# A change to a kernel

A Trainium2 kernel in raw Bass. Each change is traced through the code before it is run; then its result is given, and at the end why.

## The inputs

From the reference program:

~~~python
kernel_name = 'mk_dlrm_tower_d1_rec_r8_782db6'
~~~

The reference program's inputs, by name, type and shape:

~~~text
dense_ctx: float32 [2048, 16]
ids: int32 [2048, 32]
tbl_0: float32 [125000, 64]
tbl_1: float32 [1000, 64]
tbl_2: float32 [1000, 64]
tbl_3: float32 [1250, 64]
tbl_4: float32 [12500, 64]
tbl_5: float32 [1000, 64]
tbl_6: float32 [1250, 64]
tbl_7: float32 [12500, 64]
tbl_8: float32 [1250, 64]
tbl_9: float32 [1000, 64]
tbl_10: float32 [12500, 64]
tbl_11: float32 [1250, 64]
tbl_12: float32 [125000, 64]
tbl_13: float32 [125000, 64]
tbl_14: float32 [12500, 64]
tbl_15: float32 [12500, 64]
tbl_16: float32 [1000, 64]
tbl_17: float32 [12500, 64]
tbl_18: float32 [1000, 64]
tbl_19: float32 [1250, 64]
tbl_20: float32 [1000, 64]
tbl_21: float32 [12500, 64]
tbl_22: float32 [12500, 64]
tbl_23: float32 [1250, 64]
tbl_24: float32 [1000, 64]
tbl_25: float32 [1250, 64]
tbl_26: float32 [1000, 64]
tbl_27: float32 [1000, 64]
tbl_28: float32 [1000, 64]
tbl_29: float32 [1250, 64]
tbl_30: float32 [1000, 64]
tbl_31: float32 [1250, 64]
W_top1: float32 [544, 512]
b_top1: float32 [512]
W_top2: float32 [512, 256]
b_top2: float32 [256]
W_top3: float32 [256, 1]
L0_rec_kernels: float32 [496, 64, 64]
~~~

## The kernel

This version passes the check below. Lines that stand in the diff are not repeated here, as marked.

~~~python
from contextlib import ExitStack
import concourse.bass as bass
# ... lines 3 to 92 stand in the diff
            return ctx.enter_context(nc.sbuf_tensor(name, shape, dt))
        def pb(name, shape, dt=fp32):
# ... lines 95 to 173 stand in the diff
            nc.gpsimd.memset(ident[:], 0.0).then_inc(zeroed, 1)
# ... lines 175 to 469 stand in the diff
    from concourse.bass_utils import run_bass_kernel_spmd
# ... lines 471 to 495 stand in the diff
        "w3": np.ascontiguousarray(np.asarray(inputs["W_top3"]).reshape(H2 // P, P).T),
    }
    for f in range(F):
        arrays[f"tbl_{f}"] = np.ascontiguousarray(inputs[f"tbl_{f}"])
    nc = bacc.Bacc("TRN2", target_bir_lowering=False, num_devices=1)
    aps = {name: nc.dram_tensor(f"in_{name}", a.shape, mybir.dt.from_np(a.dtype), kind="ExternalInput").ap()
           for name, a in arrays.items()}
    out = nc.dram_tensor("out_y", (1, B), mybir.dt.float32, kind="ExternalOutput").ap()
    dlrm_tower(nc, aps["ids"], [aps[f"tbl_{f}"] for f in range(F)], aps["kmat"], aps["dense_t"],
               aps["w1"], aps["b1"], aps["w2"], aps["b2"], aps["w3"], out)
    r = run_bass_kernel_spmd(nc, [{f"in_{n}": a for n, a in arrays.items()}], core_ids=[0])
    return np.asarray(r.results[0]["out_y"]).reshape(B, 1)
~~~

## The check

Each version is built for the chip and then run in the instruction-level simulator with its race detector on. The run must end, and the outputs must be finite and agree with the reference within bounds. A version can fail by a data race, a semaphore race, a deadlock, NaN or inf, wrong values, a read of memory that it has not written, or a refusal by the build. The simulator fills memory that was never written with NaN and refuses most reads of bytes that still belong to an earlier tile.

## Change 1, to the kernel above

~~~diff
--- before.py
+++ after.py
@@ -3,90 +3,65 @@
 from concourse import mybir
 B, F, D = 2048, 32, 64
 DENSE, H1, H2 = 16, 512, 256
-HALVES = 2
-HB = B // HALVES
-NB = 512
-CH = HB // NB
-TILES = HB // 128
+P = 128
+NQ = 4
+QB = B // NQ
+TILES = QB // P
 STAGES = F // 2
+GATHERS = 2 * TILES
+GR = 4
+PR = 7
 MR = 3
-PR = 5
-P = 128
 def pair_index(i, j):
     return i * F - i * (i + 1) // 2 + j - i - 1
-def make_slots():
-    slots = []
-    for s in range(F):
-        i = F - 1 - s
-        if s % 2 == 0:
-            slots.append((s, None))
-        slots += [(s, m) for m in range(F // 2 - 1, (i + 1) // 2 - 1, -1)]
-    return slots
-SLOTS = make_slots()
-NS = len(SLOTS)
-UNITS = [(s, m) for s, m in SLOTS if m is not None]
-NU = len(UNITS)
-UNIT_OF = {}
-SLOT_OF = []
-for _k, (_s, _m) in enumerate(SLOTS):
-    if _m is not None:
-        UNIT_OF[_k] = len(SLOT_OF)
-        SLOT_OF.append(_k)
-FIRST = [[t for t, _ in SLOTS].index(s) for s in range(F)]
-UNITS_UPTO = [sum(1 for s, _ in UNITS if s <= t) for t in range(F)]
-BLOCK = 32
-BLOCKS = (NS + BLOCK - 1) // BLOCK
-ZROWS = 2 * NS
-ZIN = ZROWS + DENSE
-KC = (ZIN + P - 1) // P
-KLAST = ZIN - (KC - 1) * P
-KB = 4
-KBATCH = NU // KB
-KLEAD = 2
-KLOAD = 3
-REDUCES = NS // 2
-def block_size(b):
-    return min(BLOCK, NS - b * BLOCK)
-def first(S):
-    return S // F * NS + FIRST[S % F]
-AHEAD = 2
-TRANSPOSE_AT = {}
-STAGE_SLOT = {}
-for _G in range(AHEAD, HALVES * STAGES):
-    _k = min(first(2 * _G - 1), 12 * _G - 21) if _G < STAGES else NS - 94 + 18 * (_G - STAGES)
-    STAGE_SLOT[_G] = _k
-    for _c in range(CH):
-        TRANSPOSE_AT.setdefault(_k + _c, []).append((_G, _c))
-SPLIT_AT, STACK_AT = {}, {}
-for _G in range(AHEAD, HALVES * STAGES):
-    _k = min(max(STAGE_SLOT[_G] + 3, first(2 * _G - 3)), first(2 * _G) - 1)
-    SPLIT_AT.setdefault(_k, []).append(_G)
-    STACK_AT.setdefault(min(_k + 2, first(2 * _G)), []).append(2 * _G)
-    STACK_AT.setdefault(max(min(_k + 2, first(2 * _G)), first(2 * _G - 2)), []).append(2 * _G + 1)
-GATHERS = 2 * TILES
-GATHER_AT = {}
-for _G in range(AHEAD, HALVES * STAGES):
-    for _n in range(GATHERS):
-        _k = STAGE_SLOT[_G - 2] + CH if _G - 2 >= AHEAD else 0
-        GATHER_AT.setdefault(_k + (_n if _G >= STAGES else 0), []).append((_G, _n))
-POOL_K = 42
-def k_batches(h, k, lead):
-    if k not in UNIT_OF or UNIT_OF[k] % KB:
-        return ()
-    g = h * KBATCH + UNIT_OF[k] // KB + lead
-    return (g,) if g < HALVES * KBATCH else ()
-def units_upto(S):
-    return S // F * NU + UNITS_UPTO[S % F]
-def reduces_of_unit(g):
-    return (g // NU * NS + SLOT_OF[g % NU]) // 2 + 1
-def z_row(k, t):
-    b, kk = divmod(k, BLOCK)
-    return b * 2 * BLOCK + (kk % 2) * block_size(b) + 2 * (kk // 2) + t
+DOUBLES = []
+FIRST = []
+for _a in range(STAGES):
+    FIRST.append(len(DOUBLES))
+    DOUBLES += [(_a, _a, _m, _m) for _m in range(_a)]
+    if _a % 2:
+        DOUBLES.append((_a - 1, _a, _a - 1, _a))
+ND = len(DOUBLES)
+GROUP = 4
+NG = ND // GROUP
+QUADS = ND // 2
+BATCH = [[("u", 2 * g), ("u", 2 * g + 1)] for g in range(NG)]
+for _s, _g in enumerate((19, 22, 27, 29)):
+    BATCH[_g].append(("s", _s))
+BLOCK_ENDS = [1, 9, 17, 24, 31]
+BLOCK_OF = [sum(g > e for e in BLOCK_ENDS) for g in range(NG)]
+NB = len(BLOCK_ENDS)
+ROW = {}
+for _b in range(NB):
+    _all = [x for g in range(NG) if BLOCK_OF[g] == _b for x in BATCH[g]]
+    assert len(_all) <= 16
+    for _n, _x in enumerate(_all):
+        ROW[_x] = (_b, _n, len(_all))
+DENSE_ROW = 16
+SUMS_UPTO = [sum(1 for h in range(g + 1) for k, _ in BATCH[h] if k == "s") for g in range(NG)]
+K_LOADS = [4, 4, 8] + [16] * 7
+K_OF = [n for n, size in enumerate(K_LOADS) for _ in range(size)]
+BEFORE, AFTER = {}, {}
+for _a in range(STAGES):
+    _g = 0 if _a < 3 else FIRST[_a] // GROUP - (_a > 5)
+    BEFORE.setdefault((0, _g), []).append(("x", 0, _a))
+for _q in range(1, NQ):
+    for _n in range(H1 // P):
+        AFTER.setdefault((_q, 1 + 2 * _n), []).append(("h1", _q - 1, _n))
+    for _n in range(H2 // P):
+        AFTER.setdefault((_q, 9 + 2 * _n), []).append(("h2", _q - 1, _n))
+    AFTER.setdefault((_q, 13), []).append(("y", _q - 1, 0))
+    for _a in range(STAGES):
+        _g = (19 if _q == 1 else 32 * (_q - 1) + 10) + 7 * _a // 5
+        AFTER.setdefault(divmod(_g, NG), []).append(("x", _q, _a))
+ORDER = [e for q in range(NQ) for g in range(NG) for e in BEFORE.get((q, g), []) + AFTER.get((q, g), [])]
+PLACE = {e: n for n, e in enumerate(ORDER)}
+def z_slot(q, b):
+    return NB if b == 0 and q % 2 else b
 def dlrm_tower(nc, ids, tables, kmat, dense_t, w1, b1, w2, b2, w3, out):
-    fp32, fp32r, i32 = mybir.dt.float32, mybir.dt.float32r, mybir.dt.int32
+    fp32, i32 = mybir.dt.float32, mybir.dt.int32
     ALU = mybir.AluOpType
     ACT = mybir.ActivationFunctionType
-    z_dram = nc.dram_tensor("z_scratch", (ZROWS, B), fp32).ap()
     ctx = ExitStack()
     with ctx:
         def sb(name, shape, dt=fp32):
@@ -95,79 +70,51 @@
             return ctx.enter_context(nc.psum_tensor(name, shape, dt))
         def sem(name):
             return ctx.enter_context(nc.semaphore(name))
-        x_t = sb("x_t", [P, HALVES, STAGES, HB])
-        idx = sb("idx", [P, HALVES, F * TILES], i32)
-        gathered = sb("gathered", [P, 2, TILES, 2, D])
-        x_high = sb("x_high", [P, HB], fp32r)
-        x_low = sb("x_low", [P, HB], fp32r)
-        x_split = sb("x_split", [P, 4, HB], fp32r)
-        k_raw = sb("k_raw", [P, 2, KB * P])
-        k_high = sb("k_high", [P, 4, KB * P], fp32r)
-        k_low = sb("k_low", [P, 4, KB * P], fp32r)
-        prod = sb("prod", [P, PR, HB])
-        z_out = sb("z_out", [P, 2, NB])
+        k_sb = sb("k_sb", [P, ND, P])
+        x_t = sb("x_t", [P, 2, STAGES, QB])
+        gathered = sb("gathered", [P, GR, TILES, 2, D])
+        prod = sb("prod", [P, PR, 2, QB])
+        z_sb = sb("z_sb", [P, NB + 1, QB])
+        w1_sb = sb("w1_sb", [P, NB, H1])
+        w2_sb = sb("w2_sb", [P, H1 // P, H2])
+        h1_sb = sb("h1_sb", [P, H1 // P, QB])
+        h2_sb = sb("h2_sb", [P, H2 // P, QB])
+        y_sb = sb("y_sb", [1, QB])
+        idx = sb("idx", [P, NQ * F * TILES], i32)
         ident = sb("ident", [P, P])
-        sel = sb("sel", [P, 2 * BLOCK - 2])
+        sel = sb("sel", [P, 62])
         b1_sb = sb("b1_sb", [P, H1 // P])
         b2_sb = sb("b2_sb", [P, H2 // P])
         w3_sb = sb("w3_sb", [P, H2 // P])
-        room = x_t[:, 0, :, :].rearrange("p a b -> p (a b)")
-        at = [0]
-        def take(n):
-            at[0] += n
-            assert at[0] <= STAGES * HB
-            return room[:, at[0] - n:at[0]]
-        w1_sb = take(KC * H1).rearrange("p (k n) -> p k n", k=KC)
-        w2_sb = take(H1 // P * H2).rearrange("p (k n) -> p k n", k=H1 // P)
-        z_sb = take(2 * KC * NB).rearrange("p (r k n) -> p r k n", r=2, k=KC)
-        h1_sb = take(2 * (H1 // P) * NB).rearrange("p (r k n) -> p r k n", r=2, k=H1 // P)
-        h2_sb = take(2 * (H2 // P) * NB).rearrange("p (r k n) -> p r k n", r=2, k=H2 // P)
-        y_sb = gathered[0:1, :, :, :, :].rearrange("p a t f d -> p (a t f d)")[:, 0:B]
-        m_ps = pb("m_ps", [P, MR, HB])
-        acc = pb("acc", [P, NB])
-        tr = pb("tr", [P, NB])
+        m_ps = pb("m_ps", [P, MR, 2, QB])
+        acc = pb("acc", [P, QB])
+        tr = pb("tr", [P, QB])
+        zeroed = sem("zeroed")
         consts_ready = sem("consts_ready")
-        zeroed = sem("zeroed")
         sel_zeroed = sem("sel_zeroed")
         idx_loaded = sem("idx_loaded")
-        stage_gathered = [sem(f"stage_gathered{r}") for r in range(2)]
-        transposed = sem("transposed")
-        xt_ready = sem("xt_ready")
-        split_loaded = [sem(f"split_loaded{r}") for r in range(4)]
-        x_high_ready = sem("x_high_ready")
-        x_ready = sem("x_ready")
-        k_loaded = [sem(f"k_loaded{r}") for r in range(2)]
-        k_high_ready = sem("k_high_ready")
-        k_ready = sem("k_ready")
-        k_ready_pool = sem("k_ready_pool")
+        k_loaded = [sem(f"k_loaded{n}") for n in range(len(K_LOADS))]
+        small_loaded = sem("small_loaded")
+        weights_loaded = sem("weights_loaded")
+        dense_loaded = sem("dense_loaded")
+        stage_gathered = [sem(f"stage_gathered{r}") for r in range(GR)]
+        tr_filled = sem("tr_filled")
+        tr_kept = sem("tr_kept")
         unit_done = sem("unit_done")
         prod_ready = sem("prod_ready")
         reduced = sem("reduced")
-        z_ready = sem("z_ready")
-        z_stored = [sem(f"z_stored{r}") for r in range(2)]
-        small_loaded = sem("small_loaded")
-        weights_loaded = sem("weights_loaded")
-        z_loaded = [sem(f"z_loaded{r}") for r in range(2)]
+        summed = sem("summed")
+        z_kept = sem("z_kept")
+        h1_summed = sem("h1_summed")
         h1_ready = sem("h1_ready")
+        h2_summed = sem("h2_summed")
         h2_ready = sem("h2_ready")
         y_summed = sem("y_summed")
         y_ready = sem("y_ready")
         y_stored = sem("y_stored")
-        MLP = B // NB
-        STORES = [len(range(r, BLOCKS, 2)) for r in range(2)]
-        h1_summed = sem("h1_summed")
-        h2_summed = sem("h2_summed")
-        def h1_ps(c, n):
-            return m_ps[:, n // 2, (n % 2) * NB:(n % 2 + 1) * NB]
-        def h2_ps(c, n):
-            return m_ps[:, 2, n * NB:(n + 1) * NB]
-        def y_ps(c):
-            return tr[0:1, :]
-        def wait_k(engine, g):
-            if g < POOL_K:
-                engine.wait_ge(k_ready, g + 1)
-            else:
-                engine.wait_ge(k_ready_pool, g - POOL_K + 1)
+        LAST = NQ - 1
+        def place(what, q, n):
+            return PLACE[what, q, n] + 1
         block = ctx.enter_context(nc.Block())
         @block.gpsimd
         def _(pool):
@@ -175,295 +122,211 @@
             pool.wait_ge(zeroed, 1)
             nc.gpsimd.affine_select(out=ident[:], in_=ident[:], compare_op=ALU.not_equal, fill=1.0,
                                     base=0, pattern=[[-1, P]], channel_multiplier=1).then_inc(consts_ready, 1)
-            pool.dma_start(idx[:], ids.rearrange("h p n -> p h n")).then_inc(idx_loaded, 16)
             pool.wait_ge(idx_loaded, 16)
-            def gather(G, n):
-                h, a = divmod(G, STAGES)
-                t, f = divmod(n, 2)
-                if n == 0 and G >= 2:
-                    pool.wait_ge(transposed, (G - 1) * CH)
-                col = (2 * a + f) * TILES + t
-                nc.gpsimd.indirect_dma_start(
-                    out=gathered[:, a % 2, t, f, :], out_offset=None, in_=tables[2 * (STAGES - 1 - a) + f],
-                    in_offset=bass.IndirectOffsetOnAxis(ap=idx[:, h, col:col + 1], axis=0),
-                ).then_inc(stage_gathered[a % 2], 16)
-            def split_k(g):
-                pool.wait_ge(k_high_ready, g + 1)
-                nc.gpsimd.tensor_tensor(k_low[:, g % 4, :], k_raw[:, g % 2, :],
-                                        k_high[:, g % 4, :].bitcast(fp32), ALU.subtract).then_inc(k_ready_pool, 1)
-            for G in range(AHEAD):
+            for G in range(NQ * STAGES):
+                q, a = divmod(G, STAGES)
+                if G >= GR:
+                    pool.wait_ge(tr_filled, place("x", *divmod(G - GR, STAGES)))
                 for n in range(GATHERS):
-                    gather(G, n)
-            for h in range(HALVES):
-                for k in range(NS):
-                    for g in k_batches(h, k, KLEAD):
-                        if g >= POOL_K:
-                            split_k(g)
-                    for G, n in GATHER_AT.get(h * NS + k, ()):
-                        gather(G, n)
+                    t, f = divmod(n, 2)
+                    col = ((q * STAGES + a) * 2 + f) * TILES + t
+                    nc.gpsimd.indirect_dma_start(
+                        out=gathered[:, G % GR, t, f, :], out_offset=None, in_=tables[2 * (STAGES - 1 - a) + f],
+                        in_offset=bass.IndirectOffsetOnAxis(ap=idx[:, col:col + 1], axis=0),
+                    ).then_inc(stage_gathered[G % GR], 16)
         @block.sync
         def _(sp):
+            sp.dma_start(idx[:], ids).then_inc(idx_loaded, 16)
+            at = 0
+            for n, size in enumerate(K_LOADS):
+                sp.dma_start(k_sb[:, at:at + size, :], kmat[:, at * P:(at + size) * P].rearrange("p (d n) -> p d n", n=P)).then_inc(k_loaded[n], 16)
+                at += size
             sp.dma_start(b1_sb[:], b1).then_inc(small_loaded, 16)
             sp.dma_start(b2_sb[:], b2).then_inc(small_loaded, 16)
             sp.dma_start(w3_sb[:], w3).then_inc(small_loaded, 16)
-            def load_weights():
-                sp.wait_ge(x_ready, STAGES)
-                sp.wait_ge(reduced, REDUCES)
-                sp.wait_ge(prod_ready, NU)
-                sp.dma_start(w1_sb[:, 0:KC - 1, :], w1[0:(KC - 1) * P, :].rearrange("(k p) n -> p k n", p=P)).then_inc(weights_loaded, 16)
-                sp.dma_start(w1_sb[0:KLAST, KC - 1, :], w1[(KC - 1) * P:ZIN, :]).then_inc(weights_loaded, 16)
-                sp.dma_start(w2_sb, w2.rearrange("(k p) n -> p k n", p=P)).then_inc(weights_loaded, 16)
-            def load_z(c):
-                if c >= 2:
-                    sp.wait_ge(h1_summed, (c - 1) * (H1 // P))
-                if c % CH == 0:
-                    for r in range(2):
-                        sp.wait_ge(z_stored[r], (c // CH + 1) * STORES[r] * 64)
-                cols = slice(c * NB, (c + 1) * NB)
-                sp.dma_start(z_sb[:, c % 2, 0:KC - 1, :],
-                             z_dram[0:(KC - 1) * P, cols].rearrange("(k p) n -> p k n", p=P)).then_inc(z_loaded[c % 2], 16)
-                sp.dma_start(z_sb[0:KLAST - DENSE, c % 2, KC - 1, :], z_dram[(KC - 1) * P:ZROWS, cols]).then_inc(z_loaded[c % 2], 16)
-                sp.dma_start(z_sb[KLAST - DENSE:KLAST, c % 2, KC - 1, :], dense_t[:, cols]).then_inc(z_loaded[c % 2], 16)
-            for h in range(HALVES):
-                def load_k(g):
-                    if g >= 2:
-                        wait_k(sp, g - 2)
-                    kb = g % KBATCH
-                    for half in range(2):
-                        sp.dma_start(k_raw[half * D:half * D + D, g % 2, :],
-                                     kmat[:, kb * KB * P:(kb + 1) * KB * P]).then_inc(k_loaded[g % 2], 16)
-                def stack_x(S):
-                    a, lo, r = S // 2, (F - 1 - S) % 2 * D, S % 4
-                    if S >= 4:
-                        sp.wait_ge(unit_done, units_upto(S - 4))
-                    sp.wait_ge(x_ready, a + 1)
-                    sp.dma_start(x_split[0:D, r, :].bitcast(fp32), x_high[lo:lo + D, :].bitcast(fp32)).then_inc(split_loaded[r], 16)
-                    sp.dma_start(x_split[D:P, r, :].bitcast(fp32), x_low[lo:lo + D, :].bitcast(fp32)).then_inc(split_loaded[r], 16)
-                def store_z(b):
-                    sp.wait_ge(z_ready, h * BLOCKS + b + 1)
-                    n = block_size(b)
-                    for g in range(4):
-                        row = b * 2 * BLOCK + (g // 2) * n
-                        col = h * HB + (g % 2) * NB
-                        sp.dma_start(z_dram[row:row + n, col:col + NB],
-                                     z_out[g * BLOCK:g * BLOCK + n, b % 2, :]).then_inc(z_stored[b % 2], 16)
-                if h == 0:
-                    for kb in range(KLOAD):
-                        load_k(kb)
-                    for S in range(2 * AHEAD):
-                        stack_x(S)
-                for k in range(NS):
-                    if h and k == NS // 2:
-                        load_weights()
-                        load_z(0)
-                        load_z(1)
-                    for S in STACK_AT.get(h * NS + k, ()):
-                        stack_x(S)
-                    for g in k_batches(h, k, KLOAD):
-                        load_k(g)
-                    if k % BLOCK == 6 and k > BLOCK:
-                        store_z(k // BLOCK - 1)
-                store_z(BLOCKS - 1)
-            for c in range(2, MLP):
-                load_z(c)
-            sp.wait_ge(y_ready, MLP)
-            sp.dma_start(out, y_sb).then_inc(y_stored, 16)
-            sp.wait_ge(y_stored, 16)
+            sp.dma_start(w1_sb[:], w1.rearrange("(k p) n -> p k n", p=P)).then_inc(weights_loaded, 16)
+            sp.dma_start(w2_sb[:], w2.rearrange("(k p) n -> p k n", p=P)).then_inc(weights_loaded, 16)
+            for q in range(NQ):
+                sp.wait_ge(z_kept, q * NB + 1)
+                sp.dma_start(z_sb[DENSE_ROW:DENSE_ROW + DENSE, z_slot(q, 0), :],
+                             dense_t[:, q * QB:(q + 1) * QB]).then_inc(dense_loaded, 16)
+                if q:
+                    sp.wait_ge(tr_kept, place("y", q - 1, 0))
+                    sp.dma_start(out[:, (q - 1) * QB:q * QB], y_sb[:]).then_inc(y_stored, 16)
+            sp.wait_ge(y_ready, 1)
+            sp.dma_start(out[:, LAST * QB:NQ * QB], y_sb[:]).then_inc(y_stored, 16)
+            sp.wait_ge(y_stored, 16 * NQ)
         @block.scalar
         def _(act):
-            def keep_xt(G, c):
-                act.wait_ge(transposed, G * CH + c + 1)
-                nc.scalar.activation(x_t[:, G // STAGES, G % STAGES, c * NB:(c + 1) * NB], tr[:], ACT.Copy).then_inc(xt_ready, 1)
-            for G in range(AHEAD):
-                for c in range(CH):
-                    keep_xt(G, c)
-            for h in range(HALVES):
-                def split_k(g):
-                    act.wait_ge(k_loaded[g % 2], 32 * (g // 2 + 1))
-                    if g >= 4:
-                        act.wait_ge(unit_done, KB * (g - 3))
-                    nc.scalar.activation(k_high[:, g % 4, :], k_raw[:, g % 2, :], ACT.Copy).then_inc(k_high_ready, 1)
-                def split_x(G):
-                    for S in (2 * G - 2, 2 * G - 1) if G else ():
-                        act.wait_ge(split_loaded[S % 4], 32 * (S // 4 + 1))
-                    act.wait_ge(xt_ready, (G + 1) * CH)
-                    nc.scalar.activation(x_high[:], x_t[:, G // STAGES, G % STAGES, :], ACT.Copy).then_inc(x_high_ready, 1)
-                def keep_z(b):
-                    act.wait_ge(reduced, h * REDUCES + (b * BLOCK + block_size(b)) // 2)
-                    if h or b >= 2:
-                        act.wait_ge(z_stored[b % 2], h * (64 * STORES[b % 2]) + 64 * (b // 2))
-                    nc.scalar.activation(z_out[:, b % 2, :], acc[:], ACT.Copy).then_inc(z_ready, 1)
-                if h == 0:
-                    split_x(0)
-                    for g in range(KLEAD):
-                        split_k(g)
-                    split_x(1)
-                for k in range(NS):
-                    for G, c in TRANSPOSE_AT.get(h * NS + k, ()):
-                        keep_xt(G, c)
-                    for G in SPLIT_AT.get(h * NS + k, ()):
-                        split_x(G)
-                    for g in k_batches(h, k, KLEAD):
-                        split_k(g)
-                    if k % BLOCK == 3 and k > BLOCK:
-                        keep_z(k // BLOCK - 1)
-                keep_z(BLOCKS - 1)
+            def keep_x(q, a):
+                act.wait_ge(tr_filled, place("x", q, a))
+                if q >= 2 and a == 0:
+                    act.wait_ge(prod_ready, (q - 1) * ND)
+                    act.wait_ge(reduced, (q - 1) * QUADS)
+                    act.wait_ge(summed, (q - 1) * 4)
+                nc.scalar.activation(x_t[:, q % 2, a, :], tr[:], ACT.Copy).then_inc(tr_kept, 1)
+            def keep_h1(q, n):
+                act.wait_ge(tr_filled, place("h1", q, n))
+                nc.scalar.activation(h1_sb[:, n, :], tr[:], ACT.Relu, bias=b1_sb[:, n:n + 1]).then_inc(tr_kept, 1)
+            def keep_h2(q, n):
+                act.wait_ge(tr_filled, place("h2", q, n))
+                nc.scalar.activation(h2_sb[:, n, :], tr[:], ACT.Relu, bias=b2_sb[:, n:n + 1]).then_inc(tr_kept, 1)
+            def keep_y(q):
+                act.wait_ge(tr_filled, place("y", q, 0))
+                if q:
+                    act.wait_ge(y_stored, 16 * q)
+                nc.scalar.activation(y_sb[:], tr[0:1, :], ACT.Copy).then_inc(tr_kept, 1)
+            def keep(what, q, n):
+                if what == "x":
+                    keep_x(q, n)
+                elif what == "h1":
+                    keep_h1(q, n)
+                elif what == "h2":
+                    keep_h2(q, n)
+                else:
+                    keep_y(q)
+            def keep_z(q, g):
+                b = BLOCK_OF[g]
+                act.wait_ge(reduced, q * QUADS + 2 * (g + 1))
+                if SUMS_UPTO[g]:
+                    act.wait_ge(summed, q * 4 + SUMS_UPTO[g])
+                nc.scalar.activation(z_sb[:, z_slot(q, b), :], acc[:], ACT.Copy).then_inc(z_kept, 1)
             act.wait_ge(small_loaded, 48)
-            def keep_h1(c):
-                if c >= 2:
-                    act.wait_ge(h2_summed, (c - 1) * (H2 // P))
-                for n in range(H1 // P):
-                    act.wait_ge(h1_summed, c * (H1 // P) + n + 1)
-                    last = nc.scalar.activation(h1_sb[:, c % 2, n, :], h1_ps(c, n), ACT.Relu,
-                                                bias=b1_sb[:, n:n + 1])
-                    last.then_inc(h1_ready, 1)
-            def keep_h2(c):
-                if c >= 2:
-                    act.wait_ge(y_summed, c - 1)
-                for n in range(H2 // P):
-                    act.wait_ge(h2_summed, c * (H2 // P) + n + 1)
-                    nc.scalar.activation(h2_sb[:, c % 2, n, :], h2_ps(c, n), ACT.Relu,
-                                         bias=b2_sb[:, n:n + 1]).then_inc(h2_ready, 1)
-            keep_h1(0)
-            for c in range(MLP):
-                if c + 1 < MLP:
-                    keep_h1(c + 1)
-                keep_h2(c)
+            for q in range(NQ):
+                for g in range(NG):
+                    for what in BEFORE.get((q, g), ()):
+                        keep(*what)
+                    if g - 1 in BLOCK_ENDS:
+                        keep_z(q, g - 1)
+                    if g == 0 and q:
+                        keep_z(q - 1, NG - 1)
+                    for what in AFTER.get((q, g), ()):
+                        keep(*what)
+            keep_z(LAST, NG - 1)
+            for n in range(H1 // P):
+                act.wait_ge(h1_summed, n + 1)
+                nc.scalar.activation(h1_sb[:, n, :], m_ps[:, n // 2, n % 2, :], ACT.Relu,
+                                     bias=b1_sb[:, n:n + 1]).then_inc(h1_ready, 1)
+            for n in range(H2 // P):
+                act.wait_ge(h2_summed, n + 1)
+                nc.scalar.activation(h2_sb[:, n, :], m_ps[:, 2, n, :], ACT.Relu,
+                                     bias=b2_sb[:, n:n + 1]).then_inc(h2_ready, 1)
+            act.wait_ge(y_summed, 1)
+            act.wait_ge(y_stored, 16 * LAST)
+            nc.scalar.activation(y_sb[:], tr[0:1, :], ACT.Copy).then_inc(y_ready, 1)
         @block.vector
         def _(dve):
             nc.vector.memset(sel[:], 0.0).then_inc(sel_zeroed, 1)
             dve.wait_ge(sel_zeroed, 1)
-            nc.vector.memset(sel[0:D, BLOCK - 2:BLOCK - 1], 1.0).then_inc(consts_ready, 1)
-            nc.vector.memset(sel[D:P, BLOCK - 1:BLOCK], 1.0).then_inc(consts_ready, 1)
-            for h in range(HALVES):
-                def split_k(g):
-                    dve.wait_ge(k_high_ready, g + 1)
-                    nc.vector.tensor_tensor(k_low[:, g % 4, :], k_raw[:, g % 2, :],
-                                            k_high[:, g % 4, :].bitcast(fp32), ALU.subtract).then_inc(k_ready, 1)
-                def split_x(G):
-                    dve.wait_ge(x_high_ready, G + 1)
-                    nc.vector.tensor_tensor(x_low[:], x_t[:, G // STAGES, G % STAGES, :],
-                                            x_high[:].bitcast(fp32), ALU.subtract).then_inc(x_ready, 1)
-                if h == 0:
-                    split_x(0)
-                    for g in range(KLEAD):
-                        split_k(g)
-                    split_x(1)
-                for k in range(NS):
-                    if k in UNIT_OF:
-                        u, m = h * NU + UNIT_OF[k], SLOTS[k][1]
-                        dve.wait_ge(unit_done, u + 1)
-                        if u >= PR:
-                            dve.wait_ge(reduced, reduces_of_unit(u - PR))
-                        nc.vector.tensor_tensor(prod[:, u % PR, :], m_ps[:, u % MR, :],
-                                                x_t[:, h, STAGES - 1 - m, :], ALU.mult).then_inc(prod_ready, 1)
-                        for g in k_batches(h, k, KLEAD):
-                            if g < POOL_K:
-                                split_k(g)
-                    for G in SPLIT_AT.get(h * NS + k, ()):
-                        split_x(G)
-            for c in range(MLP):
-                dve.wait_ge(y_summed, c + 1)
-                nc.vector.tensor_copy(y_sb[0:1, c * NB:(c + 1) * NB], y_ps(c)).then_inc(y_ready, 1)
+            nc.vector.memset(sel[0:D, 30:31], 1.0).then_inc(consts_ready, 1)
+            nc.vector.memset(sel[D:P, 31:32], 1.0).then_inc(consts_ready, 1)
+            for q in range(NQ):
+                for d in range(ND):
+                    p, (_, _, u0, u1) = q * ND + d, DOUBLES[d]
+                    dve.wait_ge(unit_done, p + 1)
+                    if p >= PR:
+                        dve.wait_ge(reduced, (p - PR) // 2 + 1)
+                    if u0 == u1:
+                        other = x_t[:, q % 2, u0, :].unsqueeze(1).to_broadcast([P, 2, QB])
+                    else:
+                        other = x_t[:, q % 2, u0:u1 + 1, :]
+                    nc.vector.tensor_tensor(prod[:, p % PR, :, :], m_ps[:, p % MR, :, :], other, ALU.mult).then_inc(prod_ready, 1)
         @block.tensor
         def _(pe):
             pe.wait_ge(consts_ready, 3)
-            def transpose(G, c):
-                if c == 0:
-                    pe.wait_ge(stage_gathered[G % 2], (G // 2 + 1) * GATHERS * 16)
-                if G or c:
-                    pe.wait_ge(xt_ready, G * CH + c)
-                for t in range(NB // P):
-                    last = nc.tensor.transpose(
-                        tr[:, t * P:(t + 1) * P],
-                        gathered[:, G % 2, c * (NB // P) + t, :, :].rearrange("p f d -> p (f d)"), ident[:])
-                last.then_inc(transposed, 1)
-            for G in range(AHEAD):
-                for c in range(CH):
-                    transpose(G, c)
-            for h in range(HALVES):
-                def multiply(k):
-                    u, s = h * NU + UNIT_OF[k], SLOTS[k][0]
-                    if u % KB == 0:
-                        wait_k(pe, u // KB)
-                    if SLOTS[k - 1] != (s, SLOTS[k][1] + 1):
-                        pe.wait_ge(split_loaded[s % 4], h * (32 * F // 4) + 32 * (s // 4 + 1))
-                    if u >= MR:
-                        pe.wait_ge(prod_ready, u - MR + 1)
-                    cols = slice((u % KB) * P, (u % KB + 1) * P)
-                    for part, k_part in enumerate((k_high, k_low)):
-                        for c in range(CH):
-                            last = nc.tensor.matmul(m_ps[:, u % MR, c * NB:(c + 1) * NB], k_part[:, u // KB % 4, cols],
-                                                    x_split[:, s % 4, c * NB:(c + 1) * NB],
-                                                    start=(part == 0), stop=(part == 1))
-                    last.then_inc(unit_done, 1)
-                def reduce(t):
-                    b, q = divmod(t, BLOCK // 2)
-                    if q == 0:
-                        if h or b:
-                            pe.wait_ge(z_ready, h * BLOCKS + b)
-                    for k in (2 * t, 2 * t + 1):
-                        s, m = SLOTS[k]
-                        if m is None:
-                            pe.wait_ge(xt_ready, (h * STAGES + s // 2 + 1) * CH)
-                            data = x_t[:, h, s // 2, :]
-                        else:
-                            pe.wait_ge(prod_ready, h * NU + UNIT_OF[k] + 1)
-                            data = prod[:, (h * NU + UNIT_OF[k]) % PR, :]
-                        for c in range(CH):
-                            g = (k % 2) * 2 + c
-                            last = nc.tensor.matmul(acc[g * BLOCK:(g + 1) * BLOCK, :],
-                                                    sel[:, BLOCK - 2 - 2 * q:2 * BLOCK - 2 - 2 * q],
-                                                    data[:, c * NB:(c + 1) * NB],
-                                                    start=(q == 0), stop=(q == block_size(b) // 2 - 1))
-                    last.then_inc(reduced, 1)
-                for k in range(NS):
-                    for G, c in TRANSPOSE_AT.get(h * NS + k, ()):
-                        transpose(G, c)
-                    if k in UNIT_OF:
-                        multiply(k)
-                    if k % 2 == 0 and k > 2:
-                        reduce(k // 2 - 2)
-                reduce(REDUCES - 2)
-                reduce(REDUCES - 1)
-            pe.wait_ge(weights_loaded, 48)
-            pe.wait_ge(small_loaded, 48)
-            pe.wait_ge(prod_ready, HALVES * NU)
-            pe.wait_ge(z_ready, HALVES * BLOCKS)
-            pe.wait_ge(xt_ready, HALVES * CH * STAGES)
-            def layer1(c):
-                pe.wait_ge(z_loaded[c % 2], 48 * (c // 2 + 1))
-                for n in range(H1 // P):
-                    if c:
-                        pe.wait_ge(h1_ready, (c - 1) * (H1 // P) + n + 1)
-                    for kc in range(KC):
-                        rows = P if kc < KC - 1 else KLAST
-                        last = nc.tensor.matmul(h1_ps(c, n), w1_sb[0:rows, kc, n * P:(n + 1) * P],
-                                                z_sb[0:rows, c % 2, kc, :], start=(kc == 0), stop=(kc == KC - 1))
-                    last.then_inc(h1_summed, 1)
-            def layer2(c):
-                pe.wait_ge(h1_ready, (c + 1) * (H1 // P))
-                for n in range(H2 // P):
-                    if c:
-                        pe.wait_ge(h2_ready, (c - 1) * (H2 // P) + n + 1)
-                    for kc in range(H1 // P):
-                        last = nc.tensor.matmul(h2_ps(c, n), w2_sb[:, kc, n * P:(n + 1) * P],
-                                                h1_sb[:, c % 2, kc, :], start=(kc == 0), stop=(kc == H1 // P - 1))
-                    last.then_inc(h2_summed, 1)
-            def layer3(c):
-                pe.wait_ge(h2_ready, (c + 1) * (H2 // P))
-                if c >= 1:
-                    pe.wait_ge(y_ready, c)
-                for kc in range(H2 // P):
-                    last = nc.tensor.matmul(y_ps(c), w3_sb[:, kc:kc + 1], h2_sb[:, c % 2, kc, :],
-                                            start=(kc == 0), stop=(kc == H2 // P - 1))
-                last.then_inc(y_summed, 1)
-            layer1(0)
-            for c in range(MLP):
-                if c + 1 < MLP:
-                    layer1(c + 1)
-                layer2(c)
-                layer3(c)
+            def free_tr(what, q, n):
+                if PLACE[what, q, n]:
+                    pe.wait_ge(tr_kept, PLACE[what, q, n])
+            def transpose(q, a):
+                G = q * STAGES + a
+                pe.wait_ge(stage_gathered[G % GR], (G // GR + 1) * GATHERS * 16)
+                free_tr("x", q, a)
+                for t in range(TILES):
+                    last = nc.tensor.transpose(tr[:, t * P:(t + 1) * P],
+                                               gathered[:, G % GR, t, :, :].rearrange("p f d -> p (f d)"), ident[:])
+                last.then_inc(tr_filled, 1)
+            def layer1(q, n, to, done):
+                for b in range(NB):
+                    last = nc.tensor.matmul(to, w1_sb[:, b, n * P:(n + 1) * P], z_sb[:, z_slot(q, b), :],
+                                            start=(b == 0), stop=(b == NB - 1))
+                last.then_inc(done, 1)
+            def layer2(n, to, done):
+                for c in range(H1 // P):
+                    last = nc.tensor.matmul(to, w2_sb[:, c, n * P:(n + 1) * P], h1_sb[:, c, :],
+                                            start=(c == 0), stop=(c == H1 // P - 1))
+                last.then_inc(done, 1)
+            def layer3(to, done):
+                for c in range(H2 // P):
+                    last = nc.tensor.matmul(to, w3_sb[:, c:c + 1], h2_sb[:, c, :],
+                                            start=(c == 0), stop=(c == H2 // P - 1))
+                last.then_inc(done, 1)
+            def fill(what, q, n):
+                if what == "x":
+                    transpose(q, n)
+                    return
+                free_tr(what, q, n)
+                if what == "h1":
+                    if n == 0:
+                        pe.wait_ge(weights_loaded, 32)
+                        pe.wait_ge(z_kept, (q + 1) * NB)
+                        pe.wait_ge(dense_loaded, 16 * (q + 1))
+                    layer1(q, n, tr[:], tr_filled)
+                elif what == "h2":
+                    pe.wait_ge(tr_kept, place("h1", q, H1 // P - 1))
+                    layer2(n, tr[:], tr_filled)
+                else:
+                    pe.wait_ge(tr_kept, place("h2", q, H2 // P - 1))
+                    layer3(tr[0:1, :], tr_filled)
+            def multiply(q, d):
+                p, (a0, a1, _, _) = q * ND + d, DOUBLES[d]
+                if q == 0:
+                    pe.wait_ge(k_loaded[K_OF[d]], 16)
+                if d == 0 or a1 != DOUBLES[d - 1][1]:
+                    pe.wait_ge(tr_kept, place("x", q, a1))
+                if p >= MR:
+                    pe.wait_ge(prod_ready, p - MR + 1)
+                nc.tensor.matmul(m_ps[:, p % MR, 0, :], k_sb[0:D, d, :], x_t[0:D, q % 2, a0, :], start=True, stop=True)
+                nc.tensor.matmul(m_ps[:, p % MR, 1, :], k_sb[D:P, d, :], x_t[D:P, q % 2, a1, :],
+                                 start=True, stop=True).then_inc(unit_done, 1)
+            def reduce(q, g):
+                if g == 0 or g - 1 in BLOCK_ENDS:
+                    done = q * NB + BLOCK_OF[g]
+                    if done:
+                        pe.wait_ge(z_kept, done)
+                for kind, n in BATCH[g]:
+                    b, row, rows = ROW[kind, n]
+                    if kind == "u":
+                        pe.wait_ge(prod_ready, q * ND + 2 * n + 2)
+                    else:
+                        pe.wait_ge(tr_kept, place("x", q, 4 * n + 3))
+                    for c in range(4):
+                        data = prod[:, (q * ND + 2 * n + c // 2) % PR, c % 2, :] if kind == "u" else x_t[:, q % 2, 4 * n + c, :]
+                        last = nc.tensor.matmul(acc[c * 32:c * 32 + 32, :], sel[:, 30 - 2 * row:62 - 2 * row], data,
+                                                start=(row == 0), stop=(row == rows - 1))
+                    last.then_inc(reduced if kind == "u" else summed, 1)
+            for q in range(NQ):
+                for g in range(NG):
+                    for what in BEFORE.get((q, g), ()):
+                        fill(*what)
+                    for d in range(GROUP * g, GROUP * (g + 1)):
+                        multiply(q, d)
+                    if g:
+                        reduce(q, g - 1)
+                    elif q:
+                        reduce(q - 1, NG - 1)
+                    for what in AFTER.get((q, g), ()):
+                        fill(*what)
+            reduce(LAST, NG - 1)
+            pe.wait_ge(dense_loaded, 16 * NQ)
+            pe.wait_ge(z_kept, NQ * NB)
+            for n in range(H1 // P):
+                layer1(LAST, n, m_ps[:, n // 2, n % 2, :], h1_summed)
+            pe.wait_ge(h1_ready, H1 // P)
+            for n in range(H2 // P):
+                layer2(n, m_ps[:, 2, n, :], h2_summed)
+            pe.wait_ge(h2_ready, H2 // P)
+            pe.wait_ge(tr_kept, len(ORDER))
+            layer3(tr[0:1, :], y_summed)
 def kernel(**inputs):
     import numpy as np
     import concourse.bacc as bacc
@@ -471,25 +334,30 @@
     ids = np.asarray(inputs["ids"])
     k_in = np.asarray(inputs["L0_rec_kernels"])
     w1_in = np.asarray(inputs["W_top1"])
-    ids_l = ids.reshape(HALVES, TILES, P, STAGES, 2)[:, :, :, ::-1, :].transpose(0, 2, 3, 4, 1)
-    k_l = np.zeros((D, NU, 2, D), k_in.dtype)
-    w1_l = np.zeros((ZIN, H1), w1_in.dtype)
-    for k, (s, m) in enumerate(SLOTS):
-        i = F - 1 - s
-        if m is None:
-            w1_l[z_row(k, 0)], w1_l[z_row(k, 1)] = w1_in[i - 1], w1_in[i]
-            continue
+    ids_l = ids.reshape(NQ, TILES, P, STAGES, 2)[:, :, :, ::-1, :].transpose(2, 0, 3, 4, 1)
+    k_l = np.zeros((P, ND, P), k_in.dtype)
+    w1_l = np.zeros((NB, P, H1), w1_in.dtype)
+    for d, (a0, a1, u0, u1) in enumerate(DOUBLES):
+        b, row, _ = ROW["u", d // 2]
+        for half, (a, u) in enumerate(((a0, u0), (a1, u1))):
+            i = 2 * (STAGES - 1 - a) + half
+            for t in range(2):
+                j = 2 * (STAGES - 1 - u) + t
+                if i == j or (u0 != u1 and t == half):
+                    continue
+                p = pair_index(min(i, j), max(i, j))
+                k_l[half * D:half * D + D, d, t * D:t * D + D] = k_in[p] if i < j else k_in[p].T
+                w1_l[b, 32 * ((d % 2) * 2 + half) + 2 * row + t] = w1_in[F + p]
+    for a in range(STAGES):
+        b, row, _ = ROW["s", a // 4]
         for t in range(2):
-            if 2 * m + t > i:
-                p = pair_index(i, 2 * m + t)
-                k_l[:, UNIT_OF[k], t, :] = k_in[p]
-                w1_l[z_row(k, t)] = w1_in[F + p]
-    w1_l[ZROWS:] = w1_in[w1_in.shape[0] - DENSE:]
+            w1_l[b, 32 * (a % 4) + 2 * row + t] = w1_in[2 * (STAGES - 1 - a) + t]
+    w1_l[0, DENSE_ROW:DENSE_ROW + DENSE] = w1_in[w1_in.shape[0] - DENSE:]
     arrays = {
-        "ids": np.ascontiguousarray(ids_l).reshape(HALVES, P, F * TILES),
-        "kmat": k_l.reshape(D, NU * P),
+        "ids": np.ascontiguousarray(ids_l).reshape(P, NQ * F * TILES),
+        "kmat": k_l.reshape(P, ND * P),
         "dense_t": np.ascontiguousarray(np.asarray(inputs["dense_ctx"]).T),
-        "w1": w1_l,
+        "w1": w1_l.reshape(NB * P, H1),
         "b1": np.ascontiguousarray(np.asarray(inputs["b_top1"]).reshape(H1 // P, P).T),
         "w2": np.ascontiguousarray(inputs["W_top2"]),
         "b2": np.ascontiguousarray(np.asarray(inputs["b_top2"]).reshape(H2 // P, P).T),
~~~

### Trace

1. Hunks in order.
- Constants: quarters of QB=512, `DOUBLES`, `FIRST`, `BATCH`, `ROW`, `K_LOADS`, and the schedule `BEFORE`/`AFTER`/`ORDER`/`PLACE`.
- Allocation: `k_sb`, two-deep `x_t`, four-deep `gathered`, `prod` of 7, resident `z_sb`/`w1_sb`/`w2_sb`; PSUM `m_ps`, `acc`, `tr`; new semaphores `tr_filled`, `tr_kept`, `summed`, `z_kept`, `dense_loaded`. The DRAM scratch and the fp32r splits go.
- Pool: ring of `GR` gathers. Sync: loads, dense rows, output. Scalar: `keep_*`. Vector: products. Tensor: `fill`, `multiply`, `reduce`, tail MLP.
- Host: new layouts of ids, kmat, w1.

2. Constants. Stage a adds a entries, plus one if a is odd: 120+8 gives ND=128, NG=32, QUADS=64. `FIRST` = 0,0,2,4,8,12,18,24,32,40,50,60,72,84,98,112. Blocks hold 4, 16, 16, 14+2 and 14+2 items, so `assert len(_all) <= 16` holds. `K_LOADS` sums to 16+112=128.

3. Space. SBUF bytes per partition: k_sb 65536, x_t 65536, gathered 8192, prod 28672, z_sb 12288, w1 10240, w2 4096, h1 8192, h2 4096, y 2048, idx 2048, ident 512, sel 248, small 32. The total is 211736. The Trainium skill's SBUF page gives about 208 KiB usable, 212992. The old buffers (131072+2048+8192+8192+16384+4096+16384+20480+4096+792) also total 211736, and that version built. PSUM: `m_ps` takes 6 banks, `acc` 1, `tr` 1, which is exactly 8. It fits.

4. Is the arithmetic right? For (a,a,m,m), half 0 multiplies table 2(15-a) and half 1 the next one. `other` broadcasts stage m, whose tables are j<... Correction of direction: m<a gives j=2(15-m)+t, larger than i, so `k_in[p]` is used. For (a-1,a,a-1,a) the columns with `t == half` stay zero, and `k_in[p].T` serves i>j. The accumulator row is 32c+2row+t with c=(d%2)*2+half, the row the host writes in `w1_l`. The window `sel[:, 30 - 2 * row:62 - 2 * row]` places its ones at 2row and 2row+1; for row=15 it is 0:32. All 32 rows of each quadrant are written, so `keep_z` reads no unwritten PSUM. Dense rows 16..31 of block 0 lie above the used rows 0..7. The mapping is consistent.

5. Product ring. p waits for `reduced` >= (p-7)//2+1. For p=4g+1 that is 2g-2, which reduce(g-2), issued in group g-1, supplies. `multiply` at p waits for prod_ready p-2. For p=4g+3 it needs product 4g, whose own wait, 2g-3, is lower. No stall comes from this ring.

6. Can a product read `x_t` before it is kept? Vector waits only for `unit_done`, but `multiply` has waited for `tr_kept` of stage a1, and u never exceeds a1. In q=0 the stages sit at BEFORE groups 0,0,0,1,2,3,3,5,7,9,11,14,17,20,23,27. Stage 5 is first used at d=12 in group 3, and stage 15 at d=112 in group 28. Each comes in time.

7. Schedule of the next quarter. `_g = (19 if _q == 1 else ...) + 7 * _a // 5` gives for q=1: a=0 at 19, a=1 at 20, a=2 at 21, a=3 at 23, a=4 at 24, and so on, all in AFTER. These interleave with x(0,13) at 20, x(0,14) at 23 and x(0,15) at 27, all BEFORE. `ORDER` is therefore:
- indices 0..12: x(0,0)..x(0,12)
- 13: x(1,0)
- 14: x(0,13)
- 15: x(1,1)
- 16: x(1,2)
- 17: x(0,14)
- 18: x(1,3)

Tensor fills `tr` in exactly this order, but Pool gathers in order of G. Do the two orders agree within a ring of four?

8. Pool's wait is `pool.wait_ge(tr_filled, place("x", *divmod(G - GR, STAGES)))`.
- First trips: G=0..3 do not wait. G=4 waits for x(0,0), value 1.
- G=16, x(1,0), slot 0: waits for x(0,12), value 13. Tensor filled it in group 17. It passes.
- G=17, x(1,1), slot 1: waits for x(0,13), value 15. Tensor fills x(0,13) BEFORE group 20 and needs x(1,1) only AFTER group 20. It passes.
- G=18, x(1,2), slot 2: waits for x(0,14), value 18.

9. Tensor in AFTER of (0,21) calls transpose(1,2), G=18: `pe.wait_ge(stage_gathered[G % GR], (G // GR + 1) * GATHERS * 16)`. With GATHERS=8 that is stage_gathered[2] >= 5*8*16 = 640. Slot 2 has had G=2, 6, 10 and 14, so it stands at 4*128=512. The missing 128 come only from the gathers of G=18, and Pool issues those only at tr_filled >= 18.

10. Does anything else lift `tr_filled`? It is incremented only in `transpose`, and by `layer1`/`layer2`/`layer3` called from `fill`, all on Tensor's queue. Tensor has made indices 0..15, value 16, and stands at index 16. Value 18 needs x(0,14), which is BEFORE (0,23), later on the same queue. Tensor waits for Pool and Pool waits for Tensor. The cycle holds on every schedule, because neither wait depends on timing.

11. Might the precedence of `FIRST[_a] // GROUP - (_a > 5)` put x(0,14) earlier? 98//4=24, minus 1 is 23. The conditional applies only to _a<3. So 23 stands, against 21 for x(1,2).

12. Is some fault met before group 21? `acc`: `reduce` waits for `z_kept` at groups 2, 10 and 18; `keep_z` waits for `reduced` 4, 20 and 36, plus `summed` where due. `tr`: each fill waits for `tr_kept` equal to its own index and each keep waits for `tr_filled` one above, so the bank passes back and forth. `m_ps` is guarded by prod_ready p-2 and unit_done. The dense load waits for z_kept 1, and the next writer of that slot is in a later quarter. The single increments on last matmuls rest on the Trainium skill's TensorE page: matmuls complete in program order. Each k load and gather slot has its own semaphore, waited at full count. No earlier race shows.

13. Remaining places. `x_t` reuse for q=2 waits for prod_ready 128, reduced 64 and summed 4, all reached in group (1,0), before (1,10). The tail MLP writes `m_ps` after z_kept 20, which follows all the products. These are never reached.

14. Weighing. Values, space and the other handshakes close. The four-deep gather ring does not fit the interleaved transpose order: Tensor should stop at transpose(1,2) with stage_gathered[2]=512 of 640, and Pool at G=18 with tr_filled=16 of 18. Forecast: a deadlock, certain on every schedule.

Verdict before the run: it deadlocks (chance of passing: 3 in 100).

### Result

The version deadlocked.

~~~text
DeadlockException: Deadlock detected!
simulate(): machine quiescent with 9 timeline(s) still parked — deadlock:
  Core 0: PE waits for PL, PL waits for PE.
  Core 0: PE is stuck at I-4147 (EventSemaphore, just before kernel.py:245): stage_gathered2 (Sem119) is 512 and must be >= 640. PL I-507 (DMACopy, kernel.py:133) would add 16, but comes 1 instruction after I-506, where PL is stuck; 95 more instructions would add to it.
  Core 0: PL is stuck at I-506 (RegisterMove, just before kernel.py:133): tr_filled (Sem121) is 16 and must be >= 18. PE I-4151 (Matmult, kernel.py:245) would add 1, but comes 4 instructions after I-4147, where PE is stuck; 68 more instructions would add to it.
  Core 0: ACT is stuck at I-1731 (Activation, kernel.py:167): tr_filled (Sem121) is 16 and must be >= 17. PE I-4151 (Matmult, kernel.py:245) would add 1, but comes 4 instructions after I-4147, where PE is stuck; 68 more instructions would add to it.
  Core 0: DVE is stuck at I-2197 (EventSemaphore, just before kernel.py:233): unit_done (Sem123) is 88 and must be >= 89. PE I-4155 (Matmult, kernel.py:289) would add 1, but comes 7 instructions after I-4147, where PE is stuck; 423 more instructions would add to it.
  Core 0: SP is stuck at I-1675 (DMACopy, kernel.py:151): z_kept (Sem127) is 3 and must be >= 6. ACT I-1740 (Activation, ker
~~~

## Trying a fix

Steps 7 to 10 found it: PE at transpose(1,2) holds stage_gathered2 at 512 of 640, and PL at G=18 holds tr_filled at 16 of 18. Gathers follow G, transposes follow `ORDER`. Repair: both number the ring by the x entries of `ORDER`, leaving the interleave intact.

~~~diff
--- before.py
+++ after.py
@@ -57,4 +57,5 @@
 ORDER = [e for q in range(NQ) for g in range(NG) for e in BEFORE.get((q, g), []) + AFTER.get((q, g), [])]
 PLACE = {e: n for n, e in enumerate(ORDER)}
+STAGED = [(q, a) for what, q, a in ORDER if what == "x"]
 def z_slot(q, b):
     return NB if b == 0 and q % 2 else b
@@ -124,8 +125,7 @@
                                     base=0, pattern=[[-1, P]], channel_multiplier=1).then_inc(consts_ready, 1)
             pool.wait_ge(idx_loaded, 16)
-            for G in range(NQ * STAGES):
-                q, a = divmod(G, STAGES)
+            for G, (q, a) in enumerate(STAGED):
                 if G >= GR:
-                    pool.wait_ge(tr_filled, place("x", *divmod(G - GR, STAGES)))
+                    pool.wait_ge(tr_filled, place("x", *STAGED[G - GR]))
                 for n in range(GATHERS):
                     t, f = divmod(n, 2)
@@ -239,5 +239,5 @@
                     pe.wait_ge(tr_kept, PLACE[what, q, n])
             def transpose(q, a):
-                G = q * STAGES + a
+                G = STAGED.index((q, a))
                 pe.wait_ge(stage_gathered[G % GR], (G // GR + 1) * GATHERS * 16)
                 free_tr("x", q, a)
~~~

Each gather now waits only for a transpose four x entries earlier on Tensor's own queue, so Pool can always refill the ring. Slot and count share one position on both engines, and `col` still uses q and a. Space is unchanged. The parts after group 21 of quarter 0 have not run yet; the `z_kept`, `dense_loaded` and `y_stored` handshakes close on a recount, so a pass is likely, with a hidden race or numeric fault the risk. Chance of passing: 88 in 100.

The patched version passed the check.

The run confirms that the cycle is gone and that the outputs agree in the simulator; the patched version was not run on a chip. It does not test any hunk alone. The patch cures the fault: slot, count and release all use one position in `STAGED`. It keeps the interleave and the ring of four, and gives up only Pool's strict quarter order, so x(0,14) is gathered after x(1,2). No other printed place needs the mend.

## Why change 1 failed

The deciding rule comes from the code: a ring reused in gather order must be emptied so that no fill needs a gather that waits, itself or behind an earlier gather on Pool's queue, on a later fill. Before the change both sides began the stages in the order of G: `STAGE_SLOT` rises with G, and Pool's wait for `transposed` names an earlier transpose. A chip would hang too (not run): both waits sit on in-order streams, and the debugging page of the Trainium skill lists unsatisfiable waits as a cause.

The trace in hindsight. The forecast was right. Steps 7 to 10 decided it and hold against the message. The first run settles that no fault that stops the run is met before Tensor's wait in group 21; it compared no outputs. It says nothing of the code after that point, on which the closings of steps 4 and 13 partly rest; the patched version keeps the arithmetic, the `x_t` reuse and the tail MLP unedited, and passes.

To carry over. When a consumer may take the entries of a ring in another order than the producer fills them, list the two orders side by side. For each slot reuse check that the release it waits for, and every release that earlier entries of the producer's queue wait for, comes before the consumer's wait for the slot's new contents.
